# A change to a kernel

A Trainium2 kernel in raw Bass. Each change is traced through the code before it is run; then its result is given, and at the end why.

## The inputs

From the reference program:

~~~python
kernel_name = 'mk_cond_seq_d4_seqx_r8_4514a8'
~~~

The reference program's inputs, by name, type and shape:

~~~text
x: float32 [32, 128, 144]
cond_1152: float32 [32, 144]
L0_cond_w_mod: float32 [144, 864]
L0_cond_b_mod: float32 [864]
L0_cond_w_qkv: float32 [144, 432]
L0_cond_b_qkv: float32 [432]
L0_cond_g_q: float32 [9]
L0_cond_g_k: float32 [9]
L0_cond_w_proj: float32 [144, 144]
L0_cond_b_proj: float32 [144]
L0_cond_w1: float32 [144, 576]
L0_cond_b1: float32 [576]
L0_cond_w2: float32 [576, 144]
L0_cond_b2: float32 [144]
L1_cond_P: float32 [144, 64]
L1_cond_W: float32 [2016, 144]
L1_cond_b: float32 [2016]
L2_cond_W_qkv: float32 [144, 432]
L2_cond_b_qkv: float32 [432]
L2_cond_W_proj: float32 [144, 144]
L2_cond_b_proj: float32 [144]
L2_cond_W_fc1: float32 [144, 576]
L2_cond_b_fc1: float32 [576]
L2_cond_W_fc2: float32 [576, 144]
L2_cond_b_fc2: float32 [144]
L2_cond_W_ada: float32 [144, 864]
L2_cond_b_ada: float32 [864]
L3_cond_w_adaln: float32 [144, 864]
L3_cond_b_adaln: float32 [864]
L3_cond_w_qkv: float32 [144, 432]
L3_cond_b_qkv: float32 [432]
L3_cond_w_proj: float32 [144, 144]
L3_cond_b_proj: float32 [144]
L3_cond_w_gate: float32 [144, 4]
L3_cond_w1: float32 [4, 144, 576]
L3_cond_b1: float32 [4, 576]
L3_cond_w2: float32 [4, 576, 144]
L3_cond_b2: float32 [4, 144]
~~~

## The kernel

This version passes the check below. Parts that the changes do not touch are left out, as marked.

~~~python
from collections import deque
from contextlib import ExitStack
import numpy as np
import concourse.bass as bass
from concourse import mybir
F32 = mybir.dt.float32
F32R = mybir.dt.float32r
BF = mybir.dt.bfloat16
ALU = mybir.AluOpType
ACT = mybir.ActivationFunctionType
AX = mybir.AxisListType
B, T, C, NH, HD, FF, D = 32, 128, 144, 16, 9, 576, 64
G = 4
NG = B // G
# ... lines 15 to 18 left out
SGC = 144
LAY = (0, 2, 3)
NE = {0: 1, 2: 1, 3: 4}
# ... lines 22 to 24 left out
ROTS = {6: (0, 1), 7: (2, 3, 4, 5, 6, 7)}
X_PART = (0, 1, 2, 2, 3, 3, 3, 3)
PC = C + 4
SH_A, SC_A, G_A, SH_M, SC_M, G_M = range(6)
NQK, NVA, NT = 3, 4, 3
NGA = 3
KAT = 548
PIECES = []
for l_, part_, width_ in ((0, "q", 432), (0, "f", FCOLS[0]), (2, "q", 432), (2, "f", FCOLS[2]), (3, "q", 432),
                          (3, "f", FCOLS[3])):
    PIECES += [(l_, part_, c, min(SGC, width_ - c)) for c in range(0, width_, SGC)]
def last_piece(l, part):
    return max(j for j, p in enumerate(PIECES) if p[0] == l and p[1] == part)
def experts():
# ... lines 39 to 61 stand in the diff
def cols(x):
    return int(np.prod(x.shape[1:]))
class Probe:
    def __init__(self, name, steps):
        self.name, self.steps, self.step, self.pending, self.parts = name, steps, None, [], {}
    def walk(self):
        for self.step in self.steps:
            yield self.step
    def wait_ge(self, sem, value):
        self.pending.append((id(sem), value))
    def part(self, ns, table=None):
        if self.name == "pe" and self.step not in self.parts:
            ns += TURN
        p = Part(self.pending, ns, table)
        self.pending = []
        self.parts.setdefault(self.step, []).append(p)
        return p
# ... lines 79 to 81 left out
    def matmul(self, o, x, y, start, stop):
        n = cols(y)
        if y.dtype != F32:
            return self.part(15 + 0.43 * n if x.shape[0] > 32 else 36)
        if n <= 16:
            return self.part(300)
        return self.part(65 if cols(x) == 32 and x.shape[0] == 128 and n == 128 else 150 if x.shape[0] == 64 and n <= 128 else 8 + 1.67 * n)
    def transpose(self, o, x, y):
        return self.part(115)
# ... lines 91 to 93 left out
    def copy(self, o, x):
        return self.lane(cols(o))
# ... lines 96 to 101 left out
    def tensor_tensor(self, o, x, y, op):
        return self.part(400 + 157 * cols(o)) if op == ALU.pow else self.lane(cols(o))
    def tensor_scalar(self, o, x, s1, s2, op0, op1=None):
        if self.name == "pool":
            return self.part(460 + 1.55 * cols(o))
        return self.lane(cols(o), 0 if isinstance(s1, float) or cols(o) < 32 else 80)
# ... lines 108 to 111 left out
    def tensor_reduce(self, o, x, axis, op, negate=False):
        return self.lane(cols(x))
    def reciprocal(self, o, x):
        return self.part(60 + 6.4 * cols(o))
    def bn_stats(self, o, x):
        return self.lane(cols(x))
# ... lines 118 to 127 stand in the diff
    engines = list(probes)
    made, maker, total, parts = set(), {}, {}, {}
    for e in engines:
        parts[e] = {s: p for s, p in probes[e].parts.items() if s is not None}
        for s, ps in parts[e].items():
            for p in ps:
                for sem, by in p.signals:
# ... lines 135 to 156 left out
                todo.setdefault(s, set()).add(e)
    idle = {kind: deque(numbers) for kind, numbers in BANKS.items()}
    held, bank, before, last = {}, {}, {}, {}
    doing, running, loaded = {e: None for e in engines}, {e: False for e in engines}, "exp"
# ... lines 161 to 167 stand in the diff
        c = freed_by(*s)
        own = {sem for e in engines for x in (s, c) for p in parts[e].get(x, ()) for sem, _ in p.signals}
        return all(met([x for x in p.waits if x[0] not in own]) for e in ("act", "dve") for p in parts[e].get(c, ()))
    def could(e, s):
        if s[0] in MIXED and mixed[e][0] != s or not met(parts[e][s][0].waits):
# ... lines 173 to 179 stand in the diff
        return all(place[q[0]] - place[s] > START["lend"] for q in (heads["pe"]["s1"], heads["pe"]["s2"]) if q)
    def begin(e):
        ready = [q[0] for q in heads[e].values() if q and could(e, q[0])]
        if not ready:
            return False
        late = lambda s: START["switch"] if parts[e][s][0].table not in (None, "dma", loaded) else 0.0
        s = min(ready, key=lambda s: place[s] + late(s))
        heads[e][s[0]].popleft()
        if s[0] in MIXED:
            mixed[e].popleft()
# ... lines 190 to 204 stand in the diff
        if running[e]:
            return
        if doing[e] is None and not begin(e):
            if e == "pe" and gap is None and (idle["S"] or idle["B"]):
                gap = now, (idle["S"] or idle["B"])[-1]
            return
        if e == "pe":
            if gap is not None and doing[e][1] == 0:
                hums = int((now - gap[0] - HUM[1]) / HUM[0] / slow)
                work.append((gap[0], gap[0] + hums * HUM[0] * slow))
                for _ in range(hums):
                    use = "hum", (len(lists[e]),)
                    lists[e].insert(-1, use)
                    bank[use], before[use] = (gap[1],), {last[gap[1]]} if gap[1] in last else set()
            gap = None
# ... lines 220 to 223 left out
        ns = p.ns
        if p.table in ("exp", "gelu") and p.table != loaded:
            ns, loaded = ns + LOAD, p.table
# ... lines 227 to 246 left out
    while events:
        first = min(events)
        events.remove(first)
        now, _, e, signal = first
        if signal:
# ... lines 252 to 259 stand in the diff
                doing[e] = None
                if s in todo:
                    todo[s].discard(e)
                    if not todo[s]:
                        for use in held.pop(s, ()):
                            for b in bank[use]:
                                idle["S" if b in BANKS["S"] else "B"].append(b)
                                last[b] = use
        if not events or min(events)[0] > now:
            for e in engines:
# ... lines 270 to 309 stand in the diff
            put(p + PAIR[stage][l], stage, u)
        for stage in ("xt", "xe"):
            for k in range(2):
# ... lines 313 to 320 left out
    for m in range(NM):
# ... lines 322 to 324 left out
        for stage in ("mln", "mxh", "mxs") + (("rt",) if l == 2 else ()):
# ... lines 326 to 329 left out
        ne = NE[LAY[l]]
# ... lines 331 to 342 left out
        if m in ROTS:
            for k, r in enumerate(ROTS[m]):
# ... lines 345 to 350 left out
                put(s + 0.52, "rr", r)
                put(s + 0.58, "rw", r)
                for t in range(2):
# ... lines 354 to 363 stand in the diff
        put(s + 0.06, "qc", k)
        put(s + START["q1"], "q1", k)
        put(s + START["q2"], "q2", k)
    s = START["qr"] + START["qr step"] * D
    for k, stage in enumerate(("qm", "qv", "qg")):
# ... lines 369 to 386 left out
class Waits:
    def __init__(self, engine):
        self.engine, self.met = engine, {}
    def wait_ge(self, sem, value):
        if value > self.met.get(sem, 0) or isinstance(self.engine, Probe):
# ... lines 392 to 398 stand in the diff
    return name, PER.get(name, 1) * i + k + 1
def program(nc, a, out):
    SEM.clear()
    st = ExitStack()
    with st:
        def sb(name, shape, dt=F32):
            return st.enter_context(nc.sbuf_tensor("s_" + name, shape, dt))
        def pst(name, shape, dt=F32):
            return st.enter_context(nc.psum_tensor("p_" + name, shape, dt))
        X = sb("X", [128, B, C])
        eye = sb("eye", [128, 128])
        ltm = sb("ltm", [128, 64])
        half = sb("half", [128, 32])
        halfp = sb("halfp", [128, 1])
        WQ, WF, wp, packC, packP, w2, b1 = {}, {}, {}, {}, {}, {}, {}
# ... lines 414 to 425 left out
        with ExitStack() as early:
            def eb(name, shape):
                return early.enter_context(nc.sbuf_tensor("s_" + name, shape, F32))
            SC = eb("SC", [128, NPAIR, 2, D])
# ... lines 430 to 432 left out
            HS = eb("HS", [128, NPAIR, D])
            CS2 = eb("CS2", [128, 32, HD])
            MRS = [eb(f"MRS{i}", [32, 4, 80]) for i in range(2)]
            condT1, condT2 = eb("cT1", [128, B]), eb("cT2", [17, B])
            ex1, ex2 = eb("ex1", [128, B]), eb("ex2", [16, B])
            sT1, sT2 = eb("sT1", [128, B]), eb("sT2", [17, B])
            eye2, gqk = eb("eye2", [128, 64]), eb("gqk", [128, 32, HD])
            U1, U2, UT = eb("U1", [128, 128]), eb("U2", [16, 128]), eb("UT", [128, C])
            T1, SH, TAU, WY = eb("T1", [64, C]), eb("SH", [64, D]), eb("TAU", [64, D]), eb("WY", [64, 8, D])
            VS, sc, JK, JS, JW = eb("VS", [64, C]), eb("scq", [64, 16]), eb("JK", [64, C]), eb("JS", [64, C]), eb("JW", [128, 16])
            V1, V2, YB = eb("V1", [128, D]), eb("V2", [16, D]), eb("YB", [64, 2, D])
            WE = eb("WM1", [128, 864]), eb("WM2", [17, 864])
            ZT, WZ = RW1
# ... lines 446 to 448 left out
        packC[3] = sb("pC3", [128, 4 * 725])
# ... lines 450 to 454 left out
        SG, SGS = sb("SG", [128, 2, SGC]), sb("SGS", [80, 2, SGC])
# ... lines 456 to 458 left out
        VA = [sb(f"VA{i}", [128, NH, 32]) for i in range(NVA)]
        KT = [sb(f"KT{i}", [128, 4, 128], F32R) for i in range(NT)]
        QT = [sb(f"QT{i}", [128, 4, 128], F32R) for i in range(NT)]
# ... lines 462 to 467 left out
        OT = [sb(f"OT{i}", [128, 512]) for i in range(2)]
# ... lines 469 to 476 left out
        FM = (sb("FM1", [128, 512]), sb("FM2", [80, 512]))
# ... lines 478 to 481 left out
        H = [sb(f"H{i}", [128, 5, 512]) for i in range(2)]
        MA = [CQ[i][:].rearrange("p a b -> p (a b)").rearrange("p (n c) -> p n c", n=2) for i in range(2)]
        rt, rw, rt3 = sb("rt", [128, 8, 16]), sb("rw", [128, 2, 16]), sb("rt3", [128, 2, 64])
        WM = [(Pm[0][:, 0:1024], Pm[0][0:17, 1024:2048]), (WE[0][:, :], WE[1][:, :])]
        MR = [H[0][0:32, 2 * i:2 * i + 2, :].rearrange("p a b -> p (a b)") for i in range(2)]
        MODS = {0: (WM[0], MR[0], MRS[0]), 2: (WM[1], MR[1], MRS[1]), 3: (WM[1], MR[1], MRS[1])}
        SB = [pst("S0", [128, 2048])]
        BK = [pst(f"B{i}", [128, 512]) for i in range(4)]
        vsc = nc.dram_tensor("vscratch", (B, 4096), F32, kind="Internal").ap()
        gsc = {l: nc.dram_tensor(f"gates{l}", (B, 2, C), F32, kind="Internal").ap() for l in LAY}
# ... lines 492 to 499 left out
        place = order()
        early_end = at("re", NG - 1, 1)
        def over(stage, i):
# ... lines 503 to 547 left out
            if stage == "e6":
                return [at("e6v", i[0])]
            if stage == "e7":
# ... lines 551 to 566 stand in the diff
        def both(n, stride, first):
            v = QK[n % NQK][:, 0:2 * stride].rearrange("p (w x) -> p w x", w=2)[:, :, first:first + 512]
            return v.rearrange("p w (h s) -> p w h s", s=32)
# ... lines 570 to 581 left out
        def sync_program(e):
# ... lines 583 to 585 left out
            e.dma_start(eye[:], a["eye"]).then_inc(SEM["d_first"], 16)
            for l in (0,):
                e.dma_start(MODS[l][0][0][:, 0:864], a[f"mod{l}"][0:128]).then_inc(SEM[f"d_mod{l}"], 16)
                e.dma_start(MODS[l][0][1][:, 0:864], a[f"mod{l}"][128:145]).then_inc(SEM[f"d_mod{l}"], 16)
            xr = a["x"].rearrange("b t c -> t b c")
            e.dma_start(X[:, 0:G, :], xr[:, 0:G, :]).then_inc(SEM["d_x0"], 16)
            e.dma_start(half[:], a["half"]).then_inc(SEM["d_small"], 16)
# ... lines 593 to 636 stand in the diff
                    w.wait_ge(f"d_gs{l}", 16)
                    if n >= NGA:
                        w.wait_ge(*at("xa", n - NGA))
                    e.dma_start(GA[n % NGA][:], gsc[l][n % B:n % B + 1, 0, :].to_broadcast([128, C])).then_inc(SEM[f"d_ga{n % NGA}"], 16)
                elif stage == "md":
                    n = i[0]
                    w.wait_ge(*at("me", n))
# ... lines 644 to 646 left out
                elif stage == "gm":
                    m, hf = i
# ... lines 649 to 676 left out
        def gpsimd_program(e):
# ... lines 678 to 696 left out
            for stage, i in steps["pool"]:
# ... lines 698 to 726 left out
                    e.tensor_tensor(VEM[:, 1, :], VEM[:, 0, :], half[:, 0:G], ALU.pow).then_inc(SEM["mlp"], 1)
                elif stage == "de":
                    m, x, hf = i
# ... lines 730 to 741 left out
        def scalar_program(e):
# ... lines 743 to 746 left out
            def modulate(l, f, b, dst1, dst2, bk, s1, v1, s2, v2):
                w.wait_ge(*at("mod_ok", LAY.index(l)))
                if l == 0:
                    e.activation(dst1, bk[:, 0:128], ACT.Identity, bias=MT1[l][:, f, b:b + 1],
                                 scale=MT1[l][:, f + 1, b:b + 1]).then_inc(SEM[s1], 1)
                else:
                    w.wait_ge(s1, v1)
# ... lines 754 to 769 stand in the diff
                    k, r = j % 2, slice(c0, c0 + c)
                    W_ = (WQ if part == "q" else WF)[l]
                    w.wait_ge(f"d_sg{k}", 32 * (j // 2 + 1))
                    if l == 0 and part == "q" and c0 < 2 * C:
                        w.wait_ge("wc", c0 // C + 1)
                    if l == 2 and part == "f":
                        w.wait_ge(*at("up", HIDX[NG - 1, 0], 4))
                    e.copy(W_[0][:, r], SG[:, k, 0:c]).then_inc(SEM["wh"], 1)
                    e.copy(W_[2][:, r], SGS[:, k, 0:c]).then_inc(SEM["wh"], 1)
                elif stage == "xe":
                    n = i[0]
                    u, k, l, b = n // 2, n % 2, LAY[n // B], n % B
                    w.wait_ge(*at("xt", n))
# ... lines 783 to 835 left out
                elif stage == "me":
# ... lines 837 to 840 left out
                    e.copy(MS[n % 2][:, :], bank["mt", i][0:2 * NH, 0:128]).then_inc(SEM["me"], 1)
                elif stage == "ex":
                    n = i[0]
                    w.wait_ge(*at("s2", n))
# ... lines 845 to 851 stand in the diff
                    w.wait_ge(*at("pv", n))
                    if n >= 2:
                        w.wait_ge(*at("ot", n - 2))
                    e.copy(OT[n % 2][:], bank["pv", i][:, :]).then_inc(SEM["oe"], 1)
# ... lines 856 to 883 left out
                elif stage == "rt":
# ... lines 885 to 887 left out
                    e.activation(rt[:, 3, :], rt[:, 2, :], ACT.Exp).then_inc(SEM["rta"], 1)
                elif stage == "ue":
                    m, x, c = i
                    l, k = LAY[m // NG], HIDX[m, x]
                    n = 128 if c < 4 else 64
                    w.wait_ge(*at("up", k, c))
# ... lines 894 to 899 stand in the diff
                    w.wait_ge(f"d_pc{l}", 16)
                    e.activation(H[k % 2][0:n, c, :], bank["up", i][0:n, :], ACT.Gelu_apprx_tanh,
                                 bias=b1[l][0:n, 5 * x + c:5 * x + c + 1]).then_inc(SEM["ge"], 1)
# ... lines 903 to 915 left out
                elif stage == "rw":
# ... lines 917 to 920 left out
                    for t in range(2):
                        half_of = lambda x: x[64 * t:64 * t + 64, :].rearrange("p (a b) -> p a b", a=4)[:, t:4:2, :]
                        ins = e.copy(half_of(WZ), half_of(bank["rr", i]))
# ... lines 924 to 957 left out
                elif stage == "sq":
                    k, n = i
                    w.wait_ge(*at("sq", k, n))
                    bv = bank["sq", i][:, :].rearrange("p (a b) -> p a b", a=4)
                    e.mul(SC[:, 4 * n:4 * n + 4, 1, :], bv[:, :, 0:64], -2.0).then_inc(SEM["sqc"], 1)
        def vector_program(e):
            w = Waits(e)
            chain = [0]
            def link(ins):
                chain[0] += 1
                ins.then_inc(SEM["dseq"], 1)
            def after():
                w.wait_ge("dseq", chain[0])
# ... lines 971 to 985 left out
                e.tensor_tensor(sT[0:n, :], ex[0:n, :], cT[0:n, :], ALU.mult).then_inc(SEM["sil"], 1)
            def stats(bs, ST, MV, VE, done):
# ... lines 988 to 993 left out
                e.tensor_scalar(VE[:, 0, :], MV[:, :, 1], EPS, None, ALU.add).then_inc(SEM[done], 1)
            def normal(bs, MV, VE, XH, done):
                for k, b in enumerate(bs):
# ... lines 997 to 1009 stand in the diff
                        if q == 3:
# ... lines 1011 to 1044 stand in the diff
                        SEM["wl"], 1)
                elif stage == "ln":
                    u = i[0]
                    l, b = LAY[2 * u // B], 2 * u % B
# ... lines 1049 to 1067 left out
                    e.tensor_scalar(FA[0][:, 128 * k:128 * k + 128], bank["xt", i][:, 0:128], MT1[l][:, 1, b:b + 1],
                                    MT1[l][:, 0, b:b + 1], ALU.mult, ALU.add).then_inc(SEM["xe1v"], 1)
# ... lines 1070 to 1087 left out
                    e.tensor_scalar(s[:, 2, :], s[:, 0, :], 1.0 / HD, EPS, ALU.mult, ALU.add).then_inc(SEM["n1"], 1)
# ... lines 1089 to 1097 left out
                    e.tensor_tensor(CQ[n % 2][:, 0:NH, :], CQ[n % 2][:, 0:NH, :], gqk[:, 0:NH, :], ALU.mult).then_inc(SEM["n2"], 1)
# ... lines 1099 to 1106 left out
                    e.tensor_tensor(low_parts(n), src, high_parts(n).bitcast(F32), ALU.subtract).then_inc(SEM["r1"], 1)
# ... lines 1108 to 1112 left out
                    e.tensor_copy(QT[n % NT][:], bank["qt", i][:, :].rearrange("p (j t) -> p j t", j=4)).then_inc(
                        SEM["qev"], 1)
# ... lines 1115 to 1119 left out
                    e.tensor_reduce(MX[n % 2][:, :], bank["s1", i][:, :].rearrange("p (h k) -> p h k", h=NH), AX.X, ALU.max,
                                    negate=True).then_inc(SEM["mx"], 1)
# ... lines 1122 to 1129 left out
                    e.tensor_tensor(q[:, NH:2 * NH], f[:, :], q[:, 0:NH].bitcast(F32), ALU.subtract).then_inc(SEM["mq"], 1)
# ... lines 1131 to 1144 left out
                    e.tensor_tensor(GA[n % NGA][:], bank["pj", i][:, 0:C], GA[n % NGA][:], ALU.mult).then_inc(SEM["py"], 1)
# ... lines 1146 to 1172 left out
                    e.tensor_scalar(FM[0][:, 128 * k:128 * k + 128], bank["mxt", i][:, 0:128], MT1[l][:, 3, b:b + 1],
                                    MT1[l][:, 2, b:b + 1], ALU.mult, ALU.add).then_inc(SEM["mxe1v"], 1)
# ... lines 1175 to 1189 left out
                    e.tensor_copy(R(0), bank["rt", i][:, 0:16]).then_inc(SEM["rtv"], 1)
# ... lines 1191 to 1217 left out
                    e.tensor_tensor(W2, R2(5), rt[:, 7, 0:4].unsqueeze(2).to_broadcast([128, 4, 4]), ALU.mult).then_inc(SEM["rtv"], 1)
# ... lines 1219 to 1225 left out
                        e.tensor_tensor(GM[hf][:], yv, GM[hf][:], ALU.mult).then_inc(SEM["de"], 1)
# ... lines 1227 to 1242 left out
                            e.tensor_tensor(GM[hf][:], MA[hf], GM[hf][:], ALU.mult).then_inc(SEM["de"], 1)
# ... lines 1244 to 1266 left out
                    e.tensor_scalar(sc[:, 2:3], VS[:, 0:1], 0.0, 2.0, ALU.is_ge, ALU.mult).then_inc(SEM["q1"], 1)
# ... lines 1268 to 1295 left out
                    e.tensor_tensor(GO[:, :, :], bank["qg", i][0:64, 0:64].unsqueeze(1).to_broadcast([64, 6, D]), WY[:, 0:6, :],
                                    ALU.mult).then_inc(SEM["wyd"], 1)
                elif stage == "qz":
                    w.wait_ge(*at("wyt", 3 + 2 * i[0]))
                    e.tensor_tensor(TB[:, :, :], TB[:, :, :], bank["qz", i][0:64, 0:128].rearrange("p (a b) -> p a b", a=2),
                                    ALU.add).then_inc(SEM["wyd"], 1)
# ... lines 1302 to 1312 left out
                    e.tensor_tensor(HS[:, r, :], HS[:, r, :], bank["e3", i][:, 0:256].rearrange("p (a b) -> p a b", a=4),
                                    ALU.subtract).then_inc(SEM["e3v"], 1)
# ... lines 1315 to 1338 left out
                    e.tensor_tensor(HS[:, r, :], SC[:, r, 0, :], bank["e7", i][:, 0:256].rearrange("p (a b) -> p a b", a=4),
                                    ALU.subtract).then_inc(SEM["e7v"], 1)
                    w.wait_ge(*at("e7v", n))
                    e.tensor_copy(SC[:, r, 0, :], HS[:, r, :]).then_inc(SEM["sqb"], 1)
                elif stage == "sq":
# ... lines 1344 to 1346 left out
                    bv = bank["sq", i][:, :].rearrange("p (a b) -> p a b", a=4)
# ... lines 1348 to 1354 left out
        def tensor_program(e):
            w = Waits(e)
            w.wait_ge("d_first", 48)
            def take(stage, i):
                for f in bank_free[stage, i]:
                    w.wait_ge(*f)
                return bank[stage, i]
# ... lines 1362 to 1366 left out
            def turn(n, part, bk):
                for j in range(4):
                    c = KAT * part + 128 * j
                    r = e.transpose(bk[:, 128 * j:128 * j + 128], QK[n % NQK][:, c:c + 128].bitcast(F32), eye[:, :])
                return r
            for stage, i in steps["pe"]:
# ... lines 1373 to 1396 stand in the diff
                    bk = take(stage, i)
                    w.wait_ge(*at("xh", u, k))
                    w.wait_ge(*at("xhp", u, k))
                    e.transpose(bk[:, 0:128], XHA[:, k, 0:128], eye[:, :])
                    e.transpose(bk[0:80, 128:256], XHA[:, k, 128:208], eye[:, :]).then_inc(SEM["xt"], 1)
# ... lines 1402 to 1418 left out
                elif stage == "s1":
# ... lines 1420 to 1423 left out
                    for h in range(NH):
                        j, r = divmod(h, 4)
                        c, q = 512 * r + 128 * j, slice(32 * r, 32 * r + 27)
                        ins = e.matmul(bk[:, c:c + 128], QT[n % NT][q, j, :], KT[n % NT][q, j, :], start=True, stop=True)
# ... lines 1428 to 1433 left out
                elif stage == "s2":
# ... lines 1435 to 1437 left out
                    for h in range(NH):
                        j, r = divmod(h, 4)
                        c, q = 512 * r + 128 * j, slice(32 * r, 32 * r + 29)
                        ins = e.matmul(bk[:, c:c + 128], KT[n % NT][q, j, :], QT[n % NT][q, j, :], start=True, stop=True)
# ... lines 1442 to 1632 left out
        programs = {"sp": sync_program, "pool": gpsimd_program, "act": scalar_program, "dve": vector_program, "pe": tensor_program}
# ... lines 1634 to 1637 left out
        steps, banks, before = plan(probes, place, [id(SEM["dseq"])])
        for use, k in banks.items():
# ... lines 1640 to 1658 left out
        wm, bm, wq, bq, wp, bp, w1, b1, w2, b2 = (g[pre + n] for n in ns)
# ... lines 1660 to 1666 left out
        ms = np.zeros((80, m.shape[1]), f)
# ... lines 1668 to 1671 left out
        proj = np.zeros((201, C + 4), f)
# ... lines 1673 to 1718 left out
~~~

## The check

Each version is built for the chip and then run in the instruction-level simulator with its race detector on. The run must end, and the outputs must be finite and agree with the reference within bounds. A version can fail by a data race, a semaphore race, a deadlock, NaN or inf, wrong values, a read of memory that it has not written, or a refusal by the build. The simulator fills memory that was never written with NaN and refuses most reads of bytes that still belong to an earlier tile. The race detector takes semaphore waits and drains, with what follows from them, as order. Queue order serves between TensorE's matmuls and transposes, except in the row-tile case below; on another engine it does not order a compute instruction's write after an earlier compute instruction's read, whatever the distance. It also counts as data races, when nothing orders them, two engines on one PSUM bank and 32-partition quadrant, reads included; two matmuls from different row tiles of one tiling mode into one bank and quadrant; and two Pool instructions in which different Q7 cores both read or both write the same 16 partitions, the cores being counted from each operand's start partition. A wait on an engine's compute instruction covers its earlier compute instructions. Most reads of SBUF or PSUM bytes last written under another tensor's name are refused, padding included.

## Change 1, to the kernel above

~~~diff
--- before.py
+++ after.py
@@ -39,23 +39,21 @@
     return [(m, x) for m in range(NM) for x in range(NE[LAY[m // NG]])]
 EXPERTS = experts()
 HIDX = {mx: k for k, mx in enumerate(EXPERTS)}
-FREED = {"xt": "xe", "qt": "qe", "kt": "ke", "mt": "me", "pv": "oe", "ot": "on", "nt": "ne", "pj": "py", "mxt": "mxe",
+FREED = {"ma": "mc", "mo": "mv", "xt": "xe", "qt": "qe", "kt": "ke", "mt": "me", "pv": "oe", "ot": "on", "nt": "ne", "pj": "py", "mxt": "mxe",
          "up": "ue", "dn": "de", "rxt": "rxe", "ru": "rz", "rr": "rw", "rv": "re", "qb": "qc", "s1": "mx", "s2": "ex"}
-IN_PLACE = ("mod", "rt", "qv", "qg", "qx", "qz", "qw", "qu", "e1", "e3", "e5", "e6", "e7", "sq")
+IN_PLACE = ("rt", "qv", "qg", "qx", "qz", "qw", "qu", "e1", "e3", "e5", "e6", "e7", "sq")
 BANKS = {"S": range(0, 4), "B": range(4, 8)}
 def freed_by(stage, i):
     if stage == "qkv":
         return "v" if i[0] < B else "r1", i
     return FREED[stage], i
-def uses(step):
-    return 2 if step[0] == "mod" else 1
 def bank_kind(stage):
     if stage in ("s1", "s2"):
         return "S"
     return "B" if stage in FREED or stage == "qkv" or stage in IN_PLACE else None
 class Part:
     def __init__(self, waits, ns, table):
-        self.waits, self.ns, self.table, self.signals = waits, ns, table, []
+        self.waits, self.ns, self.table, self.signals, self.size = waits, ns, table, [], 0
     def then_inc(self, sem, by):
         self.signals.append((id(sem), by))
         return self
@@ -118,10 +116,13 @@
     def bn_aggr(self, o, x):
         return self.lane(cols(o))
     def dma_start(self, o, x):
-        return self.part(600, "dma")
-MIXED = ("mod", "wt", "rt")
+        p = self.part(550, "dma")
+        p.size = 4 * int(np.prod(o.shape))
+        return p
+MIXED = ("rt",)
 HOP = {"pe": 240, "act": 145, "dve": 130, "pool": 100, "sp": 60}
-LAND, LOAD, TURN = 2200, 1300, 60
+LAND, LOAD, TURN = 2000, 1300, 60
+RATE = 170
 WINDOW, SLOW_BELOW, FAST_ABOVE = 3413, 0.6, 0.95
 HUM = 220, 250
 def plan(probes, place, ignored):
@@ -161,7 +162,7 @@
     lists = {e: [] for e in engines}
     events, count, now = [], 0, 0.0
     work, slow, window = deque(), 2, WINDOW
-    gap = None
+    gap, queue = None, 0.0
     def met(waits):
         return all(value.get(sem, 0) >= v for sem, v in waits)
     def reader_ready(s):
@@ -173,7 +174,7 @@
             return False
         kind = bank_kind(s[0]) if e == "pe" else None
         if kind:
-            enough = len(idle["B"]) >= uses(s) or uses(s) == 1 and idle["S"] and lendable(s) if kind == "B" else len(idle["S"]) == 4
+            enough = idle["B"] or idle["S"] and lendable(s) if kind == "B" else len(idle["S"]) == 4
             return enough and (s[0] in IN_PLACE or s[0] == "qkv" or reader_ready(s))
         return True
     def lendable(s):
@@ -190,15 +191,14 @@
         lists[e].append(s)
         doing[e] = s, 0
         kind = bank_kind(s[0]) if e == "pe" else None
-        for k in range(uses(s) if kind else 0):
-            use = (s[0], s[1] + (k,)) if s[0] == "mod" else s
+        if kind:
             if kind == "S":
-                bank[use] = tuple(idle["S"])
+                bank[s] = tuple(idle["S"])
                 idle["S"].clear()
             else:
-                bank[use] = (idle["B"] or idle["S"]).popleft(),
-            before[use] = {last[b] for b in bank[use] if b in last}
-            held.setdefault(s if s[0] in IN_PLACE else freed_by(*s), []).append(use)
+                bank[s] = (idle["B"] or idle["S"]).popleft(),
+            before[s] = {last[b] for b in bank[s] if b in last}
+            held.setdefault(s if s[0] in IN_PLACE else freed_by(*s), []).append(s)
         return True
     def advance(e):
         nonlocal count, loaded, gap
@@ -252,8 +252,10 @@
             value[signal[0]] = value.get(signal[0], 0) + signal[1]
         else:
             s, k = doing[e]
+            if e == "sp":
+                queue = max(queue, now) + parts[e][s][k].size / RATE
             for x in parts[e][s][k].signals:
-                events.append((now + (LAND if parts[e][s][k].table == "dma" else HOP[e]), count, e, x))
+                events.append(((queue + LAND if e == "sp" else now + HOP[e]), count, e, x))
                 count += 1
             running[e], doing[e] = False, (s, k + 1)
             if k + 1 == len(parts[e][s]):
@@ -270,40 +272,54 @@
                 advance(e)
     assert not any(q for e in engines for q in heads[e].values()), [(e, doing[e]) for e in engines]
     return lists, bank, before
-PAIR = {"ln": (1.014, -3.858, -0.236), "xh": (-2.659, -2.746, -0.062), "xt0": (-2.083, -2.124, -1.416),
-        "xe0": (-2.918, -0.992, 0.702), "xt1": (-1.801, -1.377, -0.008), "xe1": (-2.522, -0.864, 1.614),
-        "xs": (-1.335, 2.902, 0.958)}
-TILE = {"qkv": (-0.92, -1.078, -0.617), "v": (-1.27, 0.267, -1.49), "n1": (-0.619, 3.926, 3.577), "n2": (-0.11, -0.652, 0.734),
-        "h1": (-1.068, -1.883, -3.041), "r1": (0.16, -0.461, -0.383), "qt": (0.3, 0.272, 0.045), "qe": (-0.001, 0.197, 1.774),
-        "kt": (0.605, 0.528, 0.464), "ke": (0.935, 0.922, -0.755), "mq": (1.138, 0.31, -0.039), "mt": (1.014, 0.835, -0.489),
-        "me": (1.254, -0.639, -1.337), "pv": (1.631, 1.455, -0.268), "oe": (2.313, 0.357, 0.037), "ga": (-2.151, -4.374, 3.241),
-        "ot": (2.003, -1.227, 1.978), "on": (2.191, -2.17, -1.643), "nt": (2.168, 1.628, 0.934), "ne": (2.096, -0.056, -1.281),
-        "pj": (2.962, 0.267, -1.273), "py": (2.988, 2.056, 3.446), "s1": (0.372, -0.251, 1.365), "mx": (0.402, -0.747, 2.097),
-        "s2": (1.131, 0.47, 2.057), "ex": (-1.592, 6.762, 11.356), "md": (1.18, 5.952, 7.434)}
-GROUP = {"mln": (-0.067, -0.658, 0.637), "mxh": (-1.126, 0.008, 0.204), "mxt": (1.041, 0.145, 0.708),
-         "mxe": (1.517, -0.86, -3.394), "mxs": (-1.492, -7.438, -11.689), "rt": (-10.765, -5.108, -22.617)}
-EXPERT = {"up": (1.671, -3.152, 1.262), "ue": (7.714, 1.255, 3.871), "gm": (-0.409, 5.259, 0.683), "dn": (2.438, 3.817, 3.089),
-          "de": (2.828, 3.639, 3.124)}
-STEP = {"mxt": (0.602, 0.809, 0.08), "up": (0.046, 0.699, 0.057), "dn": (0.52, 0.583, 0.716), "expert": (0.789, 0.445, 0.845)}
-START = {"layer 2": 4.649, "layer 3": 5.44, "mlp": (2.593, 2.669, 3.215), "mlp last": (2.674, 2.455, 2.102),
-         "mlp step": (4.102, 2.369, 3.882), "rot": 3.568, "rot step": 0.682, "qr": 0.055, "qr step": 0.484, "e1": -5.965,
-         "e1 step": 0.627, "e2": -0.287, "e3": -1.749, "e5": 2.713, "e6": 2.951, "sq": 6.444, "sq step": 1.461, "q1": 0.631,
-         "q2": -3.187, "switch": 3.613, "lend": 0.485}
+PAIR = {"ln": (-2.659, -2.832, -2.422), "xh": (-1.946, -2.233, -1.716), "xt0": (-1.721, -2.071, -1.418),
+        "xe0": (-1.703, -2.011, -1.346), "xt1": (-1.616, -2.071, -1.34), "xe1": (-1.478, -1.971, -1.178),
+        "xs": (-1.396, -1.873, -1.149)}
+TILE = {"qkv": (-0.95, -0.837, -0.363), "v": (-0.812, -0.715, -0.741), "n1": (-0.8, 0.113, 0.087), "n2": (-0.05, 0.113, 0.087),
+        "h1": (-0.138, -0.888, -0.914), "r1": (0.12, -0.63, -0.656), "qt": (0.36, 0.36, 0.334), "qe": (0.42, 0.42, 0.394),
+        "kt": (0.44, 0.44, 0.437), "ke": (0.5, 0.52, 0.497), "mq": (0.95, 0.92, 0.924), "mt": (1.08, 1.05, 1.069),
+        "me": (1.15, 1.151, 1.139), "pv": (1.755, 1.616, 1.534), "oe": (1.956, 1.716, 1.634), "ga": (0.5, 0.626, 0.5),
+        "ot": (2.096, 2.016, 1.748), "on": (2.197, 1.976, 1.834), "nt": (2.297, 2.055, 1.986), "ne": (2.357, 2.115, 2.046),
+        "pj": (2.436, 2.235, 2.336), "py": (2.516, 1.657, 1.758), "s1": (0.62, 0.64, 0.617), "mx": (0.68, 0.7, 0.677),
+        "s2": (1.249, 1.25, 1.239), "ex": (1.309, 1.31, 1.284), "md": (1.18, 1.181, 1.169)}
+GROUP = {"mln": (0, 0, 0), "mxh": (0.218, 0.218, 0.061), "mxt": (0.4, 0.4, 0.4), "mxe": (0.385, 0.48, 0.48),
+         "mxs": (0.967, -0.09, 0.138), "rt": (1.179, 1.384, 1.564)}
+EXPERT = {"up": (1.2, 1.202, 1.2), "ue": (1.288, 1.3, 1.253), "gm": (0.485, 0.819, 0.453), "dn": (2.467, 2.493, 2.635),
+          "de": (2.493, 2.566, 2.664)}
+STEP = {"mxt": (0.12, 0.209, 0.205), "up": (0.18, 0.18, 0.201), "dn": (0.45, 0.346, 0.541), "expert": (1, 0.829, 1)}
+START = {"layer 2": 4.5, "layer 3": 4.519, "mlp": (2.6, 2.6, 2.6), "mlp last": (2.6, 2.6, 2.6), "mlp step": (3, 3, 4), "rot": 3.4,
+         "rot step": 0.7, "qr": 0.1, "qr step": 0.48, "e1": -7, "e1 step": 0.373, "e2": -2.5, "e3": 1, "e5": 2, "e6": 3, "sq": 7,
+         "sq step": 1.435, "q1": 0.456, "q2": 0.26, "switch": 0.3, "lend": 0.3, "mod 0": -9, "mod 2": 2, "mod 3": 3, "gates": 0.2,
+         "piece": 0.4, "wq 0": -8.5, "wf 0": 0.5, "wf step": 0.3, "wq 2": 6, "wf 2": 2.4, "wq 3": 1.5, "x": -8.5, "x step": 0.4}
 def order():
     at = []
     def put(pos, stage, *i):
         at.append((pos, len(at), stage, i))
     def n_pos(n):
         return n + (0.0, START["layer 2"], START["layer 3"])[n // B]
-    put(-9.0, "mod", 0)
-    for j in range(last_piece(0, "q") + 1):
-        put(-8.5 + 0.1 * j, "wt", j)
-    for j in range(last_piece(0, "q") + 1, last_piece(0, "f") + 1):
-        put(0.5 + 0.3 * (j - 3), "wt", j)
-    put(2.0, "mod", 2)
-    put(3.0, "mod", 3)
-    for j in range(last_piece(0, "f") + 1, last_piece(2, "q") + 1):
-        put(6.0 + 0.3 * (j - 8), "wt", j)
+    for l in LAY:
+        s = START[f"mod {l}"]
+        put(s - 1.5, "mw", l)
+        for hf in range(2):
+            put(s + 0.1 * hf, "ma", l, hf)
+            put(s + 0.1 * hf + 0.05, "mc", l, hf)
+        for k, stage in enumerate(("ms", "mo", "mv")):
+            put(s + 0.2 + 0.05 * k, stage, l)
+        put(s + START["gates"], "mg", l)
+    def pieces(l, part, s, step):
+        first = min(j for j, p in enumerate(PIECES) if p[0] == l and p[1] == part)
+        put(s - 0.3, "pk", l, part)
+        for j in range(first, last_piece(l, part) + 1):
+            put(s + step * (j - first) - START["piece"], "wd", j)
+            for k, stage in enumerate(("wc", "wt", "wl")):
+                if stage != "wc" or j < 2:
+                    put(s + step * (j - first) + 0.05 * k, stage, j)
+    pieces(0, "q", START["wq 0"], 0.1)
+    pieces(0, "f", START["wf 0"], START["wf step"])
+    pieces(2, "q", START["wq 2"], 0.3)
+    for k in range(1, 4):
+        put(START["x"] + START["x step"] * k, "xl", k)
+    put(START["x"] + 2 * START["x step"], "el")
     for u in range(NA // 2):
         p, l = n_pos(2 * u), 2 * u // B
         for stage in ("ln", "xh", "xs"):
@@ -354,10 +370,9 @@
                     put(s + 0.68 + 0.05 * t, "rv", r, t)
                     put(s + 0.74 + 0.05 * t, "re", r, t)
             if m == NG - 1:
-                for j in range(last_piece(2, "q") + 1, last_piece(2, "f") + 1):
-                    put(p + 2.4 + 0.2 * (j - 11), "wt", j)
-                for j in range(last_piece(2, "f") + 1, len(PIECES)):
-                    put(s + 1.5 + 0.3 * (j - 16), "wt", j)
+                pieces(2, "f", p + START["wf 2"], 0.2)
+                pieces(3, "q", s + START["wq 3"], 0.3)
+                pieces(3, "f", s + START["wq 3"] + 0.9, 0.3)
     for k in range(D):
         s = START["qr"] + START["qr step"] * k
         put(s, "qb", k)
@@ -392,7 +407,7 @@
             self.met[sem] = value
             self.engine.wait_ge(SEM[sem], value)
 SEM = {}
-PER = {"rtv": 2, "cc": 2, "qc": 2, "xsh": 2, "mxsh": 2, "xh": 2, "xhp": 2, "mxhp": G, "mxh": G, "mxt": G, "mxe": 2 * G, "up": 5, "ge": 5,
+PER = {"mod_mm": 2, "mod_cp": 2, "rtv": 2, "cc": 2, "qc": 2, "xsh": 2, "mxsh": 2, "xh": 2, "xhp": 2, "mxhp": G, "mxh": G, "mxt": G, "mxe": 2 * G, "up": 5, "ge": 5,
        "dn": 2, "de": 2, "madd": 2, "rxt": G, "rxe_v": G, "rxe_a": G, "rv": 2, "re": 2, "sq": 4, "sqc": 4,
        "sqo": 4, "sqs": 4, "dm0": 32}
 def at(name, i=0, k=0):
@@ -551,16 +566,16 @@
                 return [at("e7v", i[0])]
             if stage == "sq":
                 return [at("sqo", i[0], i[1]), at("sqc", i[0], i[1])]
-            if stage == "mod":
-                k = LAY.index(i[0])
-                return [("mod_cp", 2 * k + 2)] if i[1] else [at("mod_tv", k)]
+            if stage == "ma":
+                return [at("mod_cp", LAY.index(i[0]), i[1])]
+            if stage == "mo":
+                return [at("mod_tv", LAY.index(i[0]))]
             if stage == "s1":
                 return [at("mx", i[0])]
             if stage == "s2":
                 return [at("ex", i[0])]
             raise ValueError(stage)
-        bank = {u: SB[0] if bank_kind(s) == "S" else BK[0] for s, i in place if bank_kind(s)
-                for u in ([(s, i + (0,)), (s, i + (1,))] if s == "mod" else [(s, i)])}
+        bank = {(s, i): SB[0] if bank_kind(s) == "S" else BK[0] for s, i in place if bank_kind(s)}
         bank_free = {u: [] for u in bank}
         def stack(n, part):
             return QK[n % NQK][:, KAT * part:KAT * part + 512].rearrange("p (h s) -> p h s", s=32)
@@ -593,44 +608,44 @@
             e.dma_start(gqk[:], a["gqk"].rearrange("a (h d) -> a h d", d=HD).to_broadcast([128, 32, HD])).then_inc(SEM["d_small"], 16)
             e.dma_start(T1[:], a["qr"]).then_inc(SEM["d_qr"], 16)
             e.dma_start(WY[:], a["wy"].rearrange("p (a b) -> p a b", a=8)).then_inc(SEM["d_qr"], 16)
-            first = True
             for stage, i in steps["sp"]:
-                if stage == "wt":
+                if stage == "mw" and i[0]:
+                    l = i[0]
+                    if l == 3:
+                        w.wait_ge(*at("mod_mm", 1, 1))
+                    e.dma_start(WM[1][0][:, 0:864], a[f"mod{l}"][0:128]).then_inc(SEM[f"d_mod{l}"], 16)
+                    e.dma_start(WM[1][1][:, 0:864], a[f"mod{l}"][128:145]).then_inc(SEM[f"d_mod{l}"], 16)
+                elif stage == "mg":
+                    l, k = i[0], LAY.index(i[0])
+                    w.wait_ge(*at("mod_cp", k, 1))
+                    e.dma_start(gsc[l], MODS[l][1][:, 0:864].rearrange("p (k c) -> p k c", c=C)[:, G_A:G_M + 1:G_M - G_A, :]).then_inc(
+                        SEM[f"d_gs{l}"], 16)
+                elif stage == "xl":
+                    r = slice(G * X_PART.index(i[0]), G * (NG - X_PART[::-1].index(i[0])))
+                    e.dma_start(X[:, r, :], xr[:, r, :]).then_inc(SEM[f"d_x{i[0]}"], 16)
+                elif stage == "el":
+                    e.dma_start(eye2[:], a["eye2"]).then_inc(SEM["d_late"], 16)
+                    e.dma_start(ltm[:], a["ltm"]).then_inc(SEM["d_late"], 16)
+                elif stage == "pk":
+                    l, part = i
+                    if l == 3:
+                        w.wait_ge(*early_end)
+                    if part == "q":
+                        e.dma_start(packP[l][0][:], a[f"proj{l}"][0:128]).then_inc(SEM[f"d_pp{l}"], 16)
+                        e.dma_start(packP[l][1][:], a[f"proj{l}"][128:201]).then_inc(SEM[f"d_pp{l}"], 16)
+                    else:
+                        if l == 2:
+                            w.wait_ge(*at("dn", HIDX[NG - 1, 0], 1))
+                        e.dma_start(packC[l][:], a[f"pack{l}"]).then_inc(SEM[f"d_pc{l}"], 16)
+                elif stage == "wd":
                     j = i[0]
                     l, part, c0, c = PIECES[j]
                     k = j % 2
                     if j >= 2:
                         w.wait_ge(*at("wl", j - 2))
-                    if l == 3:
-                        w.wait_ge(*early_end)
-                    if part == "q" and c0 == 0:
-                        e.dma_start(packP[l][0][:], a[f"proj{l}"][0:128]).then_inc(SEM[f"d_pp{l}"], 16)
-                        e.dma_start(packP[l][1][:], a[f"proj{l}"][128:201]).then_inc(SEM[f"d_pp{l}"], 16)
-                    if part == "f" and c0 == 0:
-                        if l == 2:
-                            w.wait_ge(*at("dn", HIDX[NG - 1, 0], 1))
-                        e.dma_start(packC[l][:], a[f"pack{l}"]).then_inc(SEM[f"d_pc{l}"], 16)
                     lo = c0 + (432 if part == "f" else 0)
                     e.dma_start(SG[:, k, 0:c], a[f"main{l}"][0:128, lo:lo + c]).then_inc(SEM[f"d_sg{k}"], 16)
                     e.dma_start(SGS[:, k, 0:c], a[f"mains{l}"][:, lo:lo + c]).then_inc(SEM[f"d_sg{k}"], 16)
-                    if first and j == last_piece(0, "q"):
-                        first = False
-                        e.dma_start(WM[1][0][:, 0:864], a["mod2"][0:128]).then_inc(SEM["d_mod2"], 16)
-                        e.dma_start(WM[1][1][:, 0:864], a["mod2"][128:145]).then_inc(SEM["d_mod2"], 16)
-                        for k in range(1, 4):
-                            r = slice(G * X_PART.index(k), G * (NG - X_PART[::-1].index(k)))
-                            e.dma_start(X[:, r, :], xr[:, r, :]).then_inc(SEM[f"d_x{k}"], 16)
-                        e.dma_start(eye2[:], a["eye2"]).then_inc(SEM["d_late"], 16)
-                        e.dma_start(ltm[:], a["ltm"]).then_inc(SEM["d_late"], 16)
-                elif stage == "mod":
-                    l, k = i[0], LAY.index(i[0])
-                    if l == 3:
-                        w.wait_ge("mod_cp", 4)
-                        e.dma_start(WM[1][0][:, 0:864], a["mod3"][0:128]).then_inc(SEM["d_mod3"], 16)
-                        e.dma_start(WM[1][1][:, 0:864], a["mod3"][128:145]).then_inc(SEM["d_mod3"], 16)
-                    w.wait_ge("mod_cp", 2 * k + 2)
-                    e.dma_start(gsc[l], MODS[l][1][:, 0:864].rearrange("p (k c) -> p k c", c=C)[:, G_A:G_M + 1:G_M - G_A, :]).then_inc(
-                        SEM[f"d_gs{l}"], 16)
                 elif stage == "ga":
                     n = i[0]
                     l = LAY[n // B]
@@ -754,16 +769,15 @@
                 e.activation(dst2, bk[0:80, 128:256], ACT.Identity, bias=MT2[l][:, f, b:b + 1],
                              scale=MT2[l][:, f + 1, b:b + 1]).then_inc(SEM[s2], 1)
             for stage, i in steps["act"]:
-                if stage == "mod":
-                    l = i[0]
+                if stage == "mc":
+                    l, hf = i
                     k = LAY.index(l)
+                    w.wait_ge(*at("mod_mm", k, hf))
                     if l == 3:
                         w.wait_ge("d_gs2", 16)
                         w.wait_ge(*at("mod_t", 1))
                         w.wait_ge(*at("mod_rs", 1))
-                    for hf in range(2):
-                        w.wait_ge("mod_mm", 2 * k + hf + 1)
-                        e.copy(MODS[l][1][:, 432 * hf:432 * hf + 432], bank["mod", (l, hf)][0:32, 0:432]).then_inc(SEM["mod_cp"], 1)
+                    e.copy(MODS[l][1][:, 432 * hf:432 * hf + 432], bank["ma", i][0:32, 0:432]).then_inc(SEM["mod_cp"], 1)
                 elif stage == "wt":
                     j = i[0]
                     l, part, c0, c = PIECES[j]
@@ -845,7 +859,7 @@
                     if n >= 2:
                         w.wait_ge(*at("pv", n - 2))
                     elif n == 0:
-                        w.wait_ge("mod_cp", 2)
+                        w.wait_ge(*at("mod_mm", 0, 1))
                     e.activation(Pm[n % 2][:, :], bank["s2", i][:, :], ACT.Exp, scale=SCALE).then_inc(SEM["ex"], 1)
                 elif stage == "oe":
                     n = i[0]
@@ -894,6 +908,7 @@
                     if k >= 2:
                         w.wait_ge(*at("dn", k - 2, 1))
                     else:
+                        w.wait_ge("d_gs0", 16)
                         w.wait_ge("d_gs3", 16)
                         w.wait_ge(*at("mod_t", 2))
                         w.wait_ge(*at("mod_rs", 2))
@@ -997,13 +1012,14 @@
                     m_, r_ = MV[:, k, 0:1], VE[:, 1, k:k + 1]
                     e.tensor_scalar(XH[:, k, 0:128], X[:, b, 0:128], m_, r_, ALU.subtract, ALU.mult).then_inc(SEM[done], 1)
             for stage, i in steps["dve"]:
-                if stage == "mod":
+                if stage == "ms":
                     l = i[0]
                     k = LAY.index(l)
                     mr, mrs = MODS[l][1:]
-                    w.wait_ge("mod_cp", 2 * k + 2)
+                    w.wait_ge(*at("mod_cp", k, 1))
                     if l == 3:
                         w.wait_ge(*at("mod_t", 1))
+                    after()
                     for q, kind in enumerate((SH_A, SC_A, SH_M, SC_M)):
                         ins = e.tensor_copy(mrs[:, q, :].rearrange("p (a c) -> p a c", c=16)[:, 0:5:2, :],
                                             mr[:, C * kind + 128:C * kind + 144].unsqueeze(1).to_broadcast([32, 3, 16]))
@@ -1011,34 +1027,39 @@
                             ins.then_inc(SEM["mod_rs"], 1)
                         else:
                             link(ins)
+                elif stage == "mv":
+                    l = i[0]
+                    k = LAY.index(l)
                     w.wait_ge(*at("mod_t", k))
-                    bv = bank["mod", (l, 0)][:, 0:256].rearrange("p (k c) -> p k c", k=4)
+                    bv = bank["mo", i][:, 0:256].rearrange("p (k c) -> p k c", k=4)
                     link(e.tensor_copy(MT1[l][:, :, :], bv[:, :, 0:32]))
                     e.tensor_copy(MT2[l][:, :, :], bv[0:80, :, 32:64]).then_inc(SEM["mod_tv"], 1)
                     after()
                     link(e.tensor_scalar(MT1[l][:, 1:4:2, :], MT1[l][:, 1:4:2, :], 1.0, None, ALU.add))
                     w.wait_ge(*at("mod_tv", k))
                     e.tensor_scalar(MT2[l][:, 1:4:2, :], MT2[l][:, 1:4:2, :], 1.0, None, ALU.add).then_inc(SEM["mod_ok"], 1)
-                elif stage == "wt":
+                elif stage == "wc":
+                    j = i[0]
+                    k = j % 2
+                    w.wait_ge(f"d_sg{k}", 32 * (j // 2 + 1))
+                    for n, d in ((128, SG), (80, SGS)):
+                        v = d[:, k, :].rearrange("p (h d) -> p h d", d=HD)
+                        s = JW[0:n, :]
+                        after()
+                        link(e.tensor_reduce(s, v, AX.X, ALU.add))
+                        after()
+                        link(e.tensor_scalar(s, s, 1.0 / HD, None, ALU.mult))
+                        after()
+                        ins = e.tensor_tensor(v, v, s.unsqueeze(2).to_broadcast([n, NH, HD]), ALU.subtract)
+                        if n == 80:
+                            ins.then_inc(SEM["wc"], 1)
+                        else:
+                            link(ins)
+                elif stage == "wl":
                     j = i[0]
                     l, part, c0, c = PIECES[j]
                     k, r = j % 2, slice(c0, c0 + c)
                     W_ = (WQ if part == "q" else WF)[l]
-                    if l == 0 and part == "q" and c0 < 2 * C:
-                        w.wait_ge(f"d_sg{k}", 32 * (j // 2 + 1))
-                        for n, d in ((128, SG), (80, SGS)):
-                            v = d[:, k, :].rearrange("p (h d) -> p h d", d=HD)
-                            t = JW[0:n, :]
-                            after()
-                            link(e.tensor_reduce(t, v, AX.X, ALU.add))
-                            after()
-                            link(e.tensor_scalar(t, t, 1.0 / HD, None, ALU.mult))
-                            after()
-                            ins = e.tensor_tensor(v, v, t.unsqueeze(2).to_broadcast([n, NH, HD]), ALU.subtract)
-                            if n == 80:
-                                ins.then_inc(SEM["wc"], 1)
-                            else:
-                                link(ins)
                     w.wait_ge("wh", 2 * j + 2)
                     link(e.tensor_tensor(W_[1][:, r], SG[:, k, 0:c], W_[0][:, r].bitcast(F32), ALU.subtract))
                     e.tensor_tensor(W_[2][32:49, r], SGS[32:49, k, 0:c], W_[2][32:49, r].bitcast(F32), ALU.subtract).then_inc(
@@ -1373,24 +1394,26 @@
                 if stage == "hum":
                     bk = take(stage, i)
                     e.matmul(bk[:, 0:128], eye[:, :], eye[:, :], start=True, stop=True)
-                elif stage == "mod":
+                elif stage == "ma":
+                    l, hf = i
+                    wm = MODS[l][0]
+                    w.wait_ge("sil", 2)
+                    w.wait_ge(f"d_mod{l}", 32)
+                    bk = take(stage, i)
+                    c = slice(432 * hf, 432 * hf + 432)
+                    e.matmul(bk[0:32, 0:432], sT1[:, :], wm[0][:, c], start=True, stop=False)
+                    e.matmul(bk[0:32, 0:432], sT2[:, :], wm[1][:, c], start=False, stop=True).then_inc(SEM["mod_mm"], 1)
+                elif stage == "mo":
                     l = i[0]
                     k = LAY.index(l)
-                    wm, mr, mrs = MODS[l]
-                    w.wait_ge("sil", 2)
-                    w.wait_ge(f"d_mod{l}", 32)
-                    for hf in range(2):
-                        bk = take("mod", (l, hf))
-                        c = slice(432 * hf, 432 * hf + 432)
-                        e.matmul(bk[0:32, 0:432], sT1[:, :], wm[0][:, c], start=True, stop=False)
-                        e.matmul(bk[0:32, 0:432], sT2[:, :], wm[1][:, c], start=False, stop=True).then_inc(SEM["mod_mm"], 1)
-                    bk = take("mod", (l, 0))
-                    w.wait_ge("mod_cp", 2 * k + 2)
+                    mr, mrs = MODS[l][1:]
+                    bk = take(stage, i)
+                    w.wait_ge(*at("mod_cp", k, 1))
                     w.wait_ge(*at("mod_rs", k))
                     for q, kind in enumerate((SH_A, SC_A, SH_M, SC_M)):
                         e.transpose(bk[:, 64 * q:64 * q + 32], mr[:, C * kind:C * kind + 128], eye[0:32, 0:32])
-                        t = e.transpose(bk[0:80, 64 * q + 32:64 * q + 64], mrs[:, q, :], eye[0:32, 0:32])
-                    t.then_inc(SEM["mod_t"], 1)
+                        ins = e.transpose(bk[0:80, 64 * q + 32:64 * q + 64], mrs[:, q, :], eye[0:32, 0:32])
+                    ins.then_inc(SEM["mod_t"], 1)
                 elif stage == "xt":
                     n = i[0]
                     u, k = n // 2, n % 2
~~~

### Trace

1. The hunks, in order.
- `FREED`, `IN_PLACE`, `uses`, `begin`: stage `mod` becomes `ma`/`mc` and `mo`/`mv`, one PSUM bank per use.
- `Part.size`, `RATE`, `LAND`: the planner's DMA time model. `MIXED` shrinks to `("rt",)`.
- Position tables and `order()`: new stages `mw, ma, mc, ms, mo, mv, mg, pk, wd, wc, wt, wl, xl, el`.
- `PER`: `mod_mm` and `mod_cp` count 2 per layer.
- `bank_free` rules for `ma` and `mo`.
- SP: `mw` (WM[1]), `mg` (gsc), `xl` (X), `el` (eye2, ltm), `pk` (packP, packC), `wd` (SG, SGS).
- ACT: `mc` copies to MR; `ex` n=0 waits `mod_mm`; `ue` gains `d_gs0`.
- DVE: `ms` (MRS), `mv` (MT1, MT2), `wc` (JW, SG, SGS), `wl` (W_).
- PE: `ma` and `mo`.

2. PSUM banks of the modulation. Could `ma(l,1)` or `mo` overwrite a bank still being read? `FREED["ma"]="mc"` and the free rule is `at("mod_cp", k, hf)` = 2k+hf+1. For l=0 this gives 1 and 2, for l=2 it gives 3 and 4, for l=3 it gives 5 and 6. ACT increments `mod_cp` once per `mc`, in that order. `mo` is freed by `at("mod_tv", k)`; the MT2 copy that carries it follows the MT1 copy from the same bank. Both readers are covered.

3. Weights and MR reuse. `mw` for l=3 waits `at("mod_mm",1,1)` = 4, the last matmul reading WM[1] for l=2. `mc` for l=3 waits `d_gs2` 16, `mod_t` 2 and `mod_rs` 2 before rewriting MR[1], which covers the DMA, PE and DVE readers. `ms` for l=3 waits `mod_t` 2 before rewriting MRS[1]. These close.

4. Does the weaker wait in `ex` n=0 expose anything? It writes Pm[0], where WM[0] lives. `mod_mm` 2 means both halves' matmuls have finished reading it. MR[0] is in H[0], not in Pm. In `ue`, k<2 now waits `d_gs0`, so the gates DMA has read MR[0] before H[0] is overwritten; `mod_t` 3 and `mod_rs` 3 cover the other readers.

5. Staging buffers. `wd(j)` waits `wl(j-2)`. `wl` waits `wh` = 2j+2, so ACT's two copies out of SG and SGS are complete, and DVE's own reads end in the `wl` increment. The `d_sg{k}` value is 32*(j//2+1): 32 for j=0 and j=1, 64 for j=2. Each buffer has at most one pair of DMAs in flight. No semaphore race shows here.

6. The removed block on SP. The old `wt` step waited `early_end` for every l=3 piece. Now only `pk` does. `wd` for l=3 has no such wait, and its place, s-0.4, precedes `pk` at s-0.3; SP stages are also separate heads in the planner. ACT `wt` and DVE `wl` wait only for `d_sg`, `wh`, the layer-0 case of `wc`, and the l=2 case of `up`. Question: do WQ[3] or WF[3] lie over early buffers? packC[3] is allocated just after the `early` stack closes, but the allocations of WQ[3] and WF[3] are left out. This stays an open exposure, not a proven one.

7. DVE `wc` and the scratch JW. There is one `JW = [128,16]`, and `wc(0)` and `wc(1)` both use it. In `wc(0)`, the n=128 pass runs reduce (link), scale (link), subtract (link); the n=80 pass runs reduce (link), scale (link), then a subtract that reads JW[0:80] and carries `SEM["wc"]`, not dseq. With chain value c at entry, five links make it c+5, and the fifth is the n=80 scale.

8. `wc(1)` starts with a wait for `d_sg1` ≥ 32, then `after()`, which waits dseq ≥ c+5. That is satisfied by the n=80 scale and does not include the final subtract. Its first instruction is `tensor_reduce` writing JW[0:128], over the bytes the previous subtract reads as `s.unsqueeze(2)`. DVE never waits on `wc`; only ACT does. Question: does the queue order these two? The check says that on a non-TensorE queue a compute instruction's write after an earlier compute instruction's read is not ordered, whatever the distance. The Trainium skill's VectorE page likewise says that its DRAIN does not make same-engine hazards safe without a semaphore, though what it measured was read-after-write.

9. Did the old code have the same gap? In the old `wt(0)`, the same DVE step went on to `w.wait_ge("wh", 2)`. ACT increments `wh` for j=0 only after waiting `wc` ≥ 1, so that wait covered the final subtract before `wt(1)` touched JW. The split moves this wait into `wl(0)`. The question is therefore whether `wl(0)`, or another step with a covering wait, comes between `wc(0)` and `wc(1)`.

10. Planner order. `begin` picks the lowest place among ready heads. With step 0.1, `wc(0)` is at -8.5, `wt(0)` at -8.45, `wl(0)` and `wc(1)` near -8.4. A `wl(0)` part is ready only after ACT's two copies plus hops of 130 and 145 ns past the end of `wc(0)`. Piece 1 is 128·144·4 = 73,728 bytes plus 80·144·4 = 46,080 bytes, so at `RATE` 170 it lands about 705 ns after piece 0. `wc(0)` is six dependent DVE instructions with dseq hops, longer than that. So `wc(1)` is ready when `wc(0)` ends while `wl(0)` is not, and `wc(1)` goes first. A coincidental `mv(0)` at place -8.7 could slip between and supply a later dseq; `ln` at -2.66 or `q1` after zero lose to `wc(1)` when all are ready.

11. Later trips: j=2 has no `wc`, and the remaining pieces run only `wl`, so JW is exposed once, between j=0 and j=1. Inside each `wc`, the n=128 subtract is linked and waited, so that handover is sound.

12. Weighing: the PSUM and MR splits hold. The JW write-after-read lost its covering `wh` wait and is met at the very start of the run; the l=3 exposure of step 6 would also be a race, later. The forecast is an unordered access pair in SBUF on JW.

Verdict before the run: it fails with a data race (chance of passing: 17 in 100).

### Result

The version failed with a data race.

~~~text
RaceCondition: Single-core race (core 0)
WRITE(s_JW) without proper synchronization with prior op READ(s_JW) which is DVE instruction #33, but this WRITE is only synchronized with DVE instructions through #32.
Prior Instruction I-5871 : DVE TensorTensor wait:S[m_dseq]>=22 out=[dt.float32@s_SGS_set:[[288, 80], [1, 144]]] in=[dt.float32@s_SGS_set:[[288, 80], [1, 144]], dt.float32@s_JW_set:[[16, 80], [1, 16], [0, 9]]] op=AluOpType.subtract  update:S[m_wc]++1
Current Instruction I-5873 : DVE TensorReduce wait:S[m_d_sg1]>=32 out=[dt.float32@s_JW_set:[[16, 128], [1, 16]]] in=[dt.float32@s_SG_set+144:[[288, 128], [9, 16], [1, 9]]] op=AluOpType.add axis=AxisListType.X  update:S[m_dseq]++1
~~~

## Trying a fix

Steps 7 to 10 found it: DVE #33 is the subtract in `wc(0)` that reads `s_JW` and carries `m_wc`; the `tensor_reduce` of `wc(1)`, I-5873, reaches only #32. `wc(1)` needs `wc` >= 1. Step 6 names the sibling slip: `wd` lost `early_end` for layer 3.

~~~diff
--- before.py
+++ after.py
@@ -644,4 +644,6 @@
                     if j >= 2:
                         w.wait_ge(*at("wl", j - 2))
+                    if l == 3:
+                        w.wait_ge(*early_end)
                     lo = c0 + (432 if part == "f" else 0)
                     e.dma_start(SG[:, k, 0:c], a[f"main{l}"][0:128, lo:lo + c]).then_inc(SEM[f"d_sg{k}"], 16)
@@ -1043,4 +1045,6 @@
                     k = j % 2
                     w.wait_ge(f"d_sg{k}", 32 * (j // 2 + 1))
+                    if j:
+                        w.wait_ge(*at("wc", j - 1))
                     for n, d in ((128, SG), (80, SGS)):
                         v = d[:, k, :].rearrange("p (h d) -> p h d", d=HD)
~~~

For j = 1 the new wait asks `wc` >= 1, which the final subtract of `wc(0)` supplies before `JW` is rewritten; `wc(1)` cannot block it. The layer-3 wait returns the order that the old SP step gave and should not deadlock, since the planner starts a step only when its first waits are met. A second race elsewhere in the split stages, hidden until now, is the main risk. Chance of passing: 73 in 100.

The patched version passed the check.

The run confirms that the `wc` wait ends the reported race and that neither wait deadlocks in the check; the patched version was not run on a chip. No run tested the `early_end` wait in `wd` alone. To call its loss a slip rests on left-out allocations of `WQ[3]` and `WF[3]`, and the wait gives up loading layer-3 pieces before `early_end`.

## Why change 1 failed

The deciding rule is the check's: off TensorE, queue order does not order a compute instruction's write after an earlier compute instruction's read. Before the change, the `wh` wait inside the same `wt` step protected `JW`, because ACT raises `wh` only after its `wc` wait. Whether a chip is harmed is unsettled: the Trainium skill's VectorE page measures stale same-engine read-after-write, while this is a write after a read in one in-order queue.

The trace in hindsight. The forecast was right. Steps 7 and 8 decided it, and step 9 named the lost `wh` wait, which the printed old code bears out. Step 8's "same-engine hazards" is wider than the VectorE page, whose sentence on the DRAIN names the read-after-write. Step 1 lists `wt` among the new stages, but the old `order()` already placed it.

Step 10's "lands about 705 ns after piece 0" counts only bytes over `RATE`. In the model `dma_start` also costs 550 ns each, so the two DMAs of piece 1 take 1100 ns to issue, and 705 ns would hold only with a backlog in `queue`. Its "longer than that" is a guess, since the `lane` costs are left out. The first run settles only that no covering wait came between the two pieces.

Step 12 goes too far in "would also be a race": step 6 had left it "an open exposure, not a proven one". The patched version adds `w.wait_ge(*early_end)` for layer 3 in `wd`, so its pass does not show whether the code without that wait would have failed.

To carry over. When one engine step is split into stages that can interleave, check each shared scratch buffer. If the wait that used to cover the last read moved to another stage, then off TensorE the next trip's write needs an explicit drain or another wait that covers that read: on the reader's own semaphore, on a later compute instruction of its engine, or on an engine that has itself waited for the read, as `wh` did.
